# A change to a kernel

A Trainium2 kernel in Tile. Each change is traced through the code before it is run; then its result is given, and at the end why.

## The inputs

From the reference program:

~~~python
kernel_name = 'mk_adj_preln_d4_adj_256_8db07b'
~~~

The reference program's inputs, by name, type and shape:

~~~text
x: float32 [128, 64, 256]
adj: float32 [64, 64]
L0_gnn_Wg0: float32 [256, 256]
L0_gnn_bg0: float32 [256]
L0_gnn_Wg1: float32 [256, 256]
L0_gnn_bg1: float32 [256]
L0_gnn_Wih: float32 [4, 1024, 256]
L0_gnn_Whh: float32 [4, 1024, 256]
L0_gnn_bih: float32 [4, 1024]
L0_gnn_bhh: float32 [4, 1024]
L1_gnn_W_lin: float32 [256, 256]
L1_gnn_W_val: float32 [256, 256]
L1_gnn_a: float32 [4, 64]
L1_gnn_W_out: float32 [256, 256]
L1_gnn_src: int32 [512]
L1_gnn_dst: int32 [512]
L2_gnn_W1: float32 [512, 256]
L2_gnn_b1: float32 [512]
L2_gnn_g1: float32 [512]
L2_gnn_be1: float32 [512]
L2_gnn_W2: float32 [256, 512]
L2_gnn_b2: float32 [256]
L2_gnn_g2: float32 [256]
L2_gnn_be2: float32 [256]
L3_gnn_W: float32 [256, 256]
L3_gnn_a: float32 [512, 1]
~~~

## The kernel

This version passes the check below. Parts that the changes do not touch are left out, as marked.

~~~python
from contextlib import ExitStack
from itertools import chain
import concourse.bass as bass
import concourse.tile as tile
from concourse import mybir
from concourse.masks import make_identity
from concourse._compat import with_exitstack
F32 = mybir.dt.float32
BF16 = mybir.dt.bfloat16
F32R = mybir.dt.float32r
I32 = mybir.dt.int32
AF = mybir.ActivationFunctionType
ALU = mybir.AluOpType
AX = mybir.AxisListType
P = 128
T = 64
D = 256
HEADS = 4
E = 512
NE = E // P
MAX_SKIP = 4
NEG = -1.0e30
CHUNK = 512
UNIT = 1024
GROUP = 2048
@with_exitstack
def gnn_stack_kernel(ctx: ExitStack, tc: tile.TileContext, a: dict, out: bass.AP):
    nc = tc.nc
    NTOK = out.shape[0]
    NCH = NTOK // CHUNK
    NGR = NTOK // GROUP
    const = ctx.enter_context(tc.tile_pool(name="const", bufs=1))
    dram = ctx.enter_context(tc.tile_pool(name="dram", bufs=1, space=bass.MemoryType.DRAM))
    stat = ctx.enter_context(tc.tile_pool(name="stat", bufs=4))
    hpool = ctx.enter_context(tc.tile_pool(name="hpool", bufs=2))
    psums = {"banks": None}
    def bank():
        return psums["now"].tile([P, 512], F32, tag="bank", name="bank", bufs=psums["banks"])
    def pair_bank():
# ... lines 40 to 45 stand in the diff
    def token_tiles(ap, n=0):
        return ap[n * CHUNK : (n + 1) * CHUNK, :].rearrange("(i p) d -> p i d", p=P)
    bdA = const.tile([P, P], F32, tag="bdA", name="bdA")
    adj2 = const.tile([P, T], F32, tag="adj2", name="adj2")
    adjT2 = const.tile([P, T], F32, tag="adjT2", name="adjT2")
    nc.vector.memset(bdA, 0.0)
    ident = const.tile([P, P], F32, tag="ident", name="ident")
    make_identity(nc, ident)
    eps = const.tile([P, 1], F32, tag="eps", name="eps")
    nc.vector.memset(eps, 1e-5)
    def late(ins):
        tc.keep_in_program_order(ins)
    half_power = const.tile([P, 4], F32, tag="half_power", name="half_power")
    nc.gpsimd.memset(half_power, -0.5)
    class Norm:
        def __init__(self, xt, root_on_scalar=False, keep=late):
            self.xt, self.root_on_scalar, self.keep, self.h = xt, root_on_scalar, keep, None
            self.st = stat.tile([P, 4, 6], F32, tag="ln_st", name="ln_st")
            self.mv = stat.tile([P, 4, 2], F32, tag="ln_mv", name="ln_mv")
        def stats(self, i):
            self.keep(nc.vector.bn_stats(self.st[:, i, :], self.xt[:, i, :]))
            self.keep(nc.vector.bn_aggr(self.mv[:, i, :], self.st[:, i, :]))
        def roots(self):
            mv = self.mv
            rs = self.rs = stat.tile([P, 4], F32, tag="ln_rs", name="ln_rs")
            nm = self.nm = stat.tile([P, 4], F32, tag="ln_nm", name="ln_nm")
            if self.root_on_scalar:
                nc.scalar.activation(rs, mv[:, :, 1], AF.Sqrt, bias=eps)
                nc.vector.reciprocal(rs, rs)
                nc.vector.scalar_tensor_tensor(nm, mv[:, :, 0], -1.0, rs, ALU.mult, ALU.mult)
            else:
                nc.gpsimd.tensor_scalar(rs, mv[:, :, 1], 1e-5, None, ALU.add)
                nc.gpsimd.tensor_tensor(rs, rs, half_power, ALU.pow)
                nc.gpsimd.tensor_tensor(nm, mv[:, :, 0], rs, ALU.mult)
                nc.gpsimd.tensor_scalar(nm, nm, -1.0, None, ALU.mult)
        def scaled(self, i):
            if self.h is None:
                self.h = hpool.tile([P, 4, D], F32, tag="h", name="h")
            self.keep(
                nc.scalar.activation(
                    self.h[:, i, :],
                    self.xt[:, i, :],
                    AF.Relu,
                    bias=self.nm[:, i : i + 1],
                    scale=self.rs[:, i : i + 1],
                )
            )
        def placed(self, i):
            if self.h is None:
                self.h = hpool.tile([P, 4, D], F32, tag="h", name="h")
            self.keep(
                nc.gpsimd.tensor_scalar(
                    self.h[:, i, :],
                    self.xt[:, i, :],
                    self.rs[:, i : i + 1],
                    self.nm[:, i : i + 1],
                    ALU.mult,
# ... lines 103 to 111 stand in the diff
            return self.h
    def quarter_sums(v, s):
        a11, a12, a21, a22 = v[:, 0, :, 0, :], v[:, 1, :, 0, :], v[:, 0, :, 1, :], v[:, 1, :, 1, :]
        for o, x, y, op in (
            (s[:, 0], a21, a22, ALU.add),
            (s[:, 1], s[:, 0], a11, ALU.subtract),
            (s[:, 2], a12, s[:, 1], ALU.subtract),
            (a21, a11, a21, ALU.subtract),
        ):
            nc.gpsimd.tensor_tensor(o, x, y, op)
        return {1: a11, 2: a12, 3: s[:, 2], 4: a22, 5: s[:, 0], 6: s[:, 1], 7: a21}
    def aggregate(h, bd, dst):
        for c in range(2):
            p = bank()
            for i in range(4):
                mm(p[:, i * P : (i + 1) * P], h[:, i, c * P : (c + 1) * P], bd)
            nc.vector.tensor_copy(dst[:, c, :], p)
    def transpose_features(h, dst, ip, keep=None):
        p = bank()
        for i2 in range(2):
            for c in range(2):
                k = (i2 * 2 + c) * P
                ins = nc.tensor.transpose(p[:, k : k + P], h[:, 2 * ip + i2, c * P : (c + 1) * P], ident)
                if keep and k == 0:
                    keep(ins)
        nc.scalar.activation(
            dst[:, :, ip * 256 : (ip + 1) * 256].rearrange("p c (i t) -> p i c t", i=2),
            p.rearrange("p (i c t) -> p i c t", i=2, c=2),
            AF.Relu,
        )
    def add_transposed(xt, i0, src, col):
        p = bank()
        for i2 in range(2):
            for c in range(2):
                k = (i2 * 2 + c) * P
                ins = nc.tensor.transpose(
                    p[:, k : k + P], src[:, c, col + i2 * P : col + (i2 + 1) * P], ident
# ... lines 149 to 164 left out
    def late_tables():
        with ExitStack() as setup:
            s2 = setup.enter_context(tc.tile_pool(name="s2", bufs=1, side="right"))
# ... lines 168 to 175 left out
            for h in range(2):
                r = slice(h * T, (h + 1) * T)
                nc.vector.tensor_copy(eye[r, :], ident[r, r])
# ... lines 179 to 182 left out
            nc.vector.tensor_tensor(anT, adjT2, eye, ALU.add)
            yield
            deg = s2.tile([P, 3], F32, tag="deg", name="deg")
            diag = s2.tile([P, T], F32, tag="diag", name="diag")
            nc.vector.tensor_tensor(diag, an, eye, ALU.mult)
            nc.vector.tensor_reduce(deg[:, 0:1], anT, AX.X, ALU.add)
            nc.vector.tensor_reduce(deg[:, 1:2], an, AX.X, ALU.add)
            nc.vector.tensor_reduce(deg[:, 2:3], diag, AX.X, ALU.add)
# ... lines 191 to 201 left out
            p = bank()
            mm(p[:, :T], dinv_b[:T, :], ident[:T, :T])
# ... lines 204 to 208 left out
            p = bank()
            for c in range(2):
                for k in range(2):
                    mm(
# ... lines 213 to 238 left out
    def edge_tables():
        with ExitStack() as setup:
            s1 = setup.enter_context(tc.tile_pool(name="s1", bufs=1, side="right"))
            def wide(tag, dtype=F32):
                return s1.tile([P, E], dtype, tag=tag, name=tag)
            acol = s1.tile([P, 2], F32, tag="acol", name="acol")
            nc.sync.dma_start(out=acol, in_=a["a1"])
            ahalf = s1.tile([P, 2], F32, tag="ahalf", name="ahalf")
            for h in range(HEADS):
                for c in range(2):
                    at = h % 2 * T + c * 32
                    nc.sync.dma_start(
                        out=ahalf[32 * h : 32 * h + 32, c : c + 1], in_=a["a1"][at : at + 32, h // 2 : h // 2 + 1]
                    )
            src_i = wide("wide0", I32)
            nc.sync.dma_start(out=src_i, in_=a["src"].partition_broadcast(P))
            ecol_i = s1.tile([P, 2, NE], I32, tag="ecol_i", name="ecol_i")
            for k, name in enumerate(("src", "dst")):
                nc.sync.dma_start(out=ecol_i[:, k, :], in_=a[f"{name}_col"])
            iota_i = wide("wide1", I32)
            iota = wide("iota")
            nc.gpsimd.iota(iota_i, pattern=[[1, E]], base=0, channel_multiplier=0)
            node_i = s1.tile([P, 1], I32, tag="node_i", name="node_i")
            for h in range(2):
                nc.gpsimd.iota(node_i[h * T : (h + 1) * T, :], pattern=[[1, 1]], base=0, channel_multiplier=1)
            index_i = s1.tile([P, NE], I32, tag="index_i", name="index_i")
            nc.gpsimd.iota(index_i, pattern=[[P, NE]], base=0, channel_multiplier=1)
            yield
            nc.vector.memset(afield, 0.0)
            nc.vector.memset(keep, 0.0)
            sign = s1.tile([P, 2], F32, tag="sign", name="sign")
            nc.vector.tensor_scalar(sign, ahalf, 0.0, 2.0, ALU.is_ge, ALU.mult)
            nc.vector.tensor_scalar(sign, sign, -1.0, None, ALU.add)
            nc.vector.tensor_tensor(fold, sign[:, 0:1], sign[:, 1:2], ALU.mult)
            for h in range(HEADS):
                r = slice(32 * h, 32 * h + 32)
                nc.vector.tensor_copy(afield[r, 32 + h : 33 + h], sign[r, 1:2])
            yield
            wlin = s1.tile([P, 2, D], F32, tag="wlin", name="wlin")
            nc.sync.dma_start(out=wlin, in_=a["W_linT"])
# ... lines 279 to 288 stand in the diff
            signed = s1.tile([P, 2, D], F32, tag="signed", name="signed")
            wq = s1.tile([P, 2, D + HEADS], F32, tag="wq", name="wq")
            nc.vector.tensor_tensor(signed, wlin, arow.unsqueeze(1).to_broadcast([P, 2, D]), ALU.mult)
            nc.vector.tensor_reduce(
                wq[:, :, D:], signed.rearrange("p k (h d) -> p k h d", h=HEADS), AX.X, ALU.add
            )
            yield
            nc.vector.tensor_scalar(wq[:, :, D:], wq[:, :, D:], 0.25, None, ALU.mult)
            nc.scalar.activation(arow, arow, AF.Abs)
            for k in range(2):
                nc.vector.tensor_tensor(
                    wq[:, k, :D].rearrange("p (c h j) -> p h c j", c=2, h=HEADS),
                    wlin[:, k, :].rearrange("p (h c j) -> p h c j", c=2, h=HEADS),
                    arow.rearrange("p (h c j) -> p h c j", c=2, h=HEADS),
                    ALU.mult,
                )
            nc.sync.dma_start(out=wq_mem, in_=wq)
            node = s1.tile([P, 1], F32, tag="node", name="node")
            nc.vector.tensor_copy(node, node_i)
            yield
            nc.vector.tensor_copy(iota, iota_i)
            key_b = wide("wide2")
            nc.vector.tensor_copy(key_b, src_i)
            yield
            nc.vector.scalar_tensor_tensor(key_b, key_b, float(E), iota, ALU.mult, ALU.add)
            ecol = s1.tile([P, 2, NE], F32, tag="ecol", name="ecol")
            nc.vector.tensor_copy(ecol, ecol_i)
            index = s1.tile([P, NE], F32, tag="index", name="index")
            nc.vector.tensor_copy(index, index_i)
            key = s1.tile([P, NE], F32, tag="key", name="key")
            nc.vector.scalar_tensor_tensor(key, ecol[:, 0, :], float(E), index, ALU.mult, ALU.add)
            yield
            for k in range(NF):
                nc.sync.dma_start(
                    out=fields1[k].rearrange("(p r) c -> p (r c)", p=P).rearrange("p (k c) -> p k c", c=256),
                    in_=keep[:, :256].unsqueeze(1).to_broadcast([P, FIELD * T // P // 256, 256]),
# ... lines 325 to 338 left out
            for k, end in enumerate((src, dst)):
# ... lines 340 to 342 left out
                p = bank()
                for ec in range(NE):
                    mm(p, spread[:, ec, :], moved[:, ec, :], ec == 0, ec == NE - 1)
# ... lines 346 to 351 left out
            p = bank()
            for ec in range(NE):
                nc.tensor.transpose(p[:, ec * P : (ec + 1) * P], both[:, ec * P : (ec + 1) * P], ident)
# ... lines 355 to 392 left out
            p = bank()
            mm(p[:T, :], adj2[:T, :], src[:T, :])
# ... lines 395 to 397 left out
            p = bank()
            mm(p, ones[:T, :], dst[:T, :])
# ... lines 400 to 404 left out
    w0 = l0out.enter_context(tc.tile_pool(name="w0", bufs=1, side="right"))
    with ExitStack() as l0:
# ... lines 407 to 431 left out
        bias = w0.tile([P, MAX_SKIP, 8], F32, tag="bias", name="bias")
        bias2 = w0.tile([P, MAX_SKIP, 8], F32, tag="bias2", name="bias2")
        ones = w0.tile([P, P], F32, tag="ones", name="ones")
        nc.vector.memset(ones, 1.0)
        weights = {}
        with ExitStack() as conv:
            psums["now"] = conv.enter_context(
                tc.tile_pool(name="psum0", bufs=8, space=bass.MemoryType.PSUM, reuse_waits="tile")
            )
            def cpool(name, bufs):
                return conv.enter_context(tc.tile_pool(name=name, bufs=bufs, reuse_waits="tile"))
            xin = cpool("xin", 4)
            g0 = cpool("g0", 5)
            wc = cpool("wc", 1)
            hop = cpool("hop", 3)
            def load_x(n):
                xt = xin.tile([P, 4, D], F32, tag="xin", name="xin")
                nc.sync.dma_start(out=xt, in_=token_tiles(a["x"], n))
                return xt
            coming = {0: xin.tile([P, 4, D], F32, tag="xin", name="xin")}
            first_x = token_tiles(a["x"], 0)
            for i in range(4):
                nc.sync.dma_start(out=coming[0][:, i, :], in_=first_x[:, i, :])
            for src_, dst_ in (("adjT", adjT2), ("adj", adj2)):
                for h in range(2):
                    nc.scalar.dma_start(out=dst_[h * T : (h + 1) * T, :], in_=a[src_])
            coming[1] = load_x(1)
            wg0 = wc.tile([P, 2, D], F32, tag="wg0", name="wg0")
            nc.sync.dma_start(out=wg0, in_=a["Wg0"])
            bg0 = wc.tile([P, 2], F32, tag="bg0", name="bg0")
            nc.scalar.dma_start(out=bg0, in_=a["bg0"])
            wg1 = wc.tile([P, 2, D], F32, tag="wg1", name="wg1")
            nc.sync.dma_start(out=wg1, in_=a["Wg1"])
            bg1 = wc.tile([P, D], F32, tag="bg1", name="bg1")
            nc.scalar.dma_start(out=bg1, in_=a["bg1"].partition_broadcast(P))
            for n in (2, 3):
                coming[n] = load_x(n)
            nc.sync.dma_start(out=bias, in_=a["bih"])
            nc.sync.dma_start(out=bias2, in_=a["bhh"])
# ... lines 471 to 483 stand in the diff
                aggT = g0.tile([P, 2, CHUNK], F32, tag="aggT", name="aggT")
                h1T = g0.tile([P, 2, CHUNK], F32, tag="h1T", name="h1T")
                aggregate(h, bdA, aggT)
                yield
                for c in range(2):
                    p = bank()
                    for k in range(2):
                        mm(p, wg0[:, k, c * P : (c + 1) * P], aggT[:, k, :], k == 0, k == 1)
                    nc.vector.scalar_tensor_tensor(
                        h1T[:, c, :].rearrange("p (b t) -> p b t", t=T),
                        rsum_b,
                        bg0[:, c : c + 1],
                        p.rearrange("p (b t) -> p b t", t=T),
                        ALU.mult,
                        ALU.add,
                    )
                    nc.scalar.activation(h1T[:, c, :], h1T[:, c, :], AF.Relu)
                yield
                z = aggT.rearrange("p c t -> p (c t)").rearrange("p (i d) -> p i d", i=4)
                for ip in range(2):
                    p = bank()
                    for i2 in range(2):
                        i = 2 * ip + i2
                        for k in range(2):
                            mm(
                                p[:, i2 * D : (i2 + 1) * D],
                                h1T[:, k, i * P : (i + 1) * P],
                                wg1[:, k, :],
                                k == 0,
                                k == 1,
                            )
                    nc.vector.tensor_tensor(
                        z[:, 2 * ip : 2 * ip + 2, :],
                        p.rearrange("p (i d) -> p i d", i=2),
                        bg1.unsqueeze(1).to_broadcast([P, 2, D]),
                        ALU.add,
                    )
                yield
                if n < NCH // 2:
                    col = n % 2 * CHUNK
                    dst = hTs0[n // 4][:, n % 4 // 2, :, col : col + CHUNK]
                else:
                    dst = hop.tile([P, 2, CHUNK], F32, tag="hop", name="hop")
                for c in range(2):
                    p = bank()
                    for i in range(4):
                        mm(p[:, i * P : (i + 1) * P], z[:, i, c * P : (c + 1) * P], bdA)
                    nc.scalar.activation(dst[:, c, :], p, AF.Relu)
                if n >= NCH // 2:
                    nc.sync.dma_start(out=hmem[n], in_=dst)
            tables = chain(edge_tables(), late_tables())
            under_way = []
# ... lines 536 to 542 stand in the diff
                        next(tables, None)
# ... lines 544 to 550 stand in the diff
            tc.tile_pool(name="psuml", bufs=1, space=bass.MemoryType.PSUM, reuse_waits="tile")
        )
        psums["now"], psums["banks"] = psl, 2
        def lpool(name, bufs):
            return l0.enter_context(tc.tile_pool(name=name, bufs=bufs, reuse_waits="tile"))
        NMAX = 16 * (T // 3)
        xop = lpool("xop", 2)
        hop = lpool("hop2", 2)
        cp = lpool("cp", 2)
        gp = lpool("gp", 8)
        xres = l0out.enter_context(
            tc.tile_pool(name="xres", bufs=4, side="right", reuse_waits="tile")
        )
        class Step:
            def __init__(self, phase, w, g, b0, nb, t, state):
                self.phase, self.w, self.g, self.b0, self.nb, self.t, self.state = phase, w, g, b0, nb, t, state
                self.nw = T // w
                self.N = nb * self.nw
                self.hq = hTs0[g % 2].rearrange("p u k t -> p (u k) t")
                self.gates = (0, 2, 1, 3) if t else (0, 2, 3)
                self.act = {}
            def nodes(self, blocks, s):
                c0 = self.b0 * T
                if self.w == 3:
                    v = self.hq[:, blocks, c0 : c0 + self.nb * T].rearrange("p q (b t) -> p q b t", t=T)
                    return v[:, :, :, s : s + 61 : 3]
                return self.hq[:, blocks, c0 + s : c0 + self.nb * T - self.w + s + 1 : self.w]
            def as_nodes(self, ap):
                return ap.rearrange("p q (b n) -> p q b n", n=self.nw) if self.w == 3 else ap
            def prepare(self, beside):
                N, t = self.N, self.t
                apart = beside is not None and beside.t == 0 and beside.w > 1
                if apart and self.w > 2 and t == 0:
                    apart = False
                x = xop.tile([P, 7 * NMAX], F32, tag="x", name="xop")
                if self.w == 1:
# ... lines 587 to 626 left out
            def new_gate(self, q):
                N = self.N
                if self.w == 1:
                    ts = [gp.tile([P, 4 * NMAX], F32, tag="gate", name="gate")[:, : 2 * N] for _ in range(2)]
# ... lines 631 to 639 left out
            def func(self, q, out, in_, j):
                nc.scalar.activation(
# ... lines 642 to 644 left out
                    bias=bias[:, self.w - 1, 2 * q + j : 2 * q + j + 1],
                )
            def gate(self, q):
                N = self.N
                pa = psl.tile([P, 512], F32, tag="pa", name="pa", bufs=3)
                pb = psl.tile([P, 512], F32, tag="bank", name="pb", bufs=2)
# ... lines 651 to 732 left out
        def group_out(g, c):
            for u in range(2):
                n = 4 * g + 2 * u + c
                xt = residual.pop(n)
                for ip in range(2):
                    add_transposed(xt, 2 * ip, hTs0[g % 2][:, u], c * CHUNK + ip * 256)
# ... lines 739 to 744 left out
        def first_norms1(norms):
            for step in range(8):
                if step < 4:
                    for i in range(2):
                        norms[step // 2].stats(step % 2 * 2 + i)
# ... lines 750 to 767 left out
        for slot in range(len(tasks) + 2):
            new = tasks[slot] if slot < len(tasks) else None
            if slot == len(tasks):
                for _ in norm_steps:
# ... lines 772 to 774 left out
                for ip in range(2):
                    transpose_features(norms1[0].h, first_hT, ip, late)
            if new:
                step = steps[new[0]]
                one = step.gate(new[1])
                next(one)
            if len(flight) > 1:
                old = flight.pop(0)
                next(old[1], None)
                next(flight[-1][1])
            elif flight and not new:
                old = flight.pop(0)
# ... lines 787 to 791 left out
            if new:
                next(one)
                flight.append((new, one))
                at, k = new[0], new[2]
                while outs and outs[0][0] <= slot:
                    group_out(*outs.pop(0)[1:])
# ... lines 798 to 804 left out
            while later and later[0][0] <= slot:
                _, kind, n = later.pop(0)
                residual[n] = fetch_x(n)
            next(norm_steps, None)
            while later_weights and later_weights[0][0] <= slot:
                _, ph = later_weights.pop(0)
                weights["ih", ph] = Weights("ih", phases[ph], late)
            if old:
                (at, q, k), step = old[0], steps[old[0][0]]
                if k == len(step.gates) - 1:
                    if at + 1 == len(steps) or steps[at + 1].phase != step.phase:
                        phase_over(step.phase)
                    if step.phase == len(phases) - 1 and step.t == 1 and step.g == NGR - 1:
# ... lines 818 to 820 left out
                        for n in range(2):
                            xt = flat[:, n, :].rearrange("p (i d) -> p i d", i=4)
                            nc.sync.dma_start(out=xt, in_=xa[n])
                            norms1[n] = Norm(xt)
# ... lines 825 to 827 left out
        last_outs = [(g, c) for _, g, c in outs]
    psums["banks"] = None
    with ExitStack() as l1:
# ... lines 831 to 861 left out
        hTs, queries, values, scores, waiting = {}, {}, {}, {}, []
        sums_of, values_bank = {}, [None]
        vec, w12t = {}, {}
        def layer2_weights():
            w12 = ctx.enter_context(tc.tile_pool(name="w12", bufs=1, side="right"))
            w1T = w12.tile([P, 2, 512], F32, tag="w1T", name="w1T")
            nc.sync.dma_start(out=w1T, in_=a["W1T"])
# ... lines 869 to 871 left out
            w1Q = quarter_sums(w1T.rearrange("p k (q j m) -> p k q j m", q=2, j=2), w1S)
# ... lines 873 to 877 left out
            w12t.update(w1T=w1T, w2T=w2T, w1Q=w1Q, x_rs=x_rs, x_nm=x_nm)
        def sums1(m, tiles):
            if m >= NCH:
                return
            if m not in norms1:
                norms1[m] = Norm(coming1.pop(m))
            for i in tiles:
                norms1[m].stats(i)
            if tiles[-1] == 3:
                norms1[m].roots()
        def turn1(m):
# ... lines 889 to 891 left out
            for ip in range(2):
                transpose_features(norms1[m].h, hTs[m], ip, late)
        def project(it):
# ... lines 895 to 898 left out
            p = bank()
            if not i % 2:
                values_bank[0] = bank()
# ... lines 902 to 923 left out
            if i == 3 and n < NCH - KEPT:
                nc.gpsimd.dma_start(out=xv_mem[n], in_=values.pop(n))
# ... lines 926 to 948 left out
        def score(q, lrs):
            g, i = q // 8, q % 8
            if i == 0:
                scores[g] = bank()
# ... lines 953 to 963 left out
        def linear_part(g):
            s = sums_of.pop(g)
# ... lines 966 to 972 left out
        def edge_softmax(g):
# ... lines 974 to 999 left out
            p = bank()
            for ec in range(NE):
                ins = nc.tensor.transpose(p[:, ec * P : (ec + 1) * P], e[:, ec * P : (ec + 1) * P], ident)
# ... lines 1003 to 1061 left out
        def fetch(n):
            if n in values:
                xv = values.pop(n)
# ... lines 1065 to 1094 left out
        def weigh(n):
            xv, att = fetched.pop(n), turned.pop(n)
# ... lines 1097 to 1118 left out
        def put_out(n, yT, halves=(0, 1)):
            xt = fetched_x[n]
            for b in halves:
                p = bank()
# ... lines 1123 to 1154 left out
        def step_behind():
            while behind:
# ... lines 1157 to 1159 left out
                except StopIteration:
                    behind.pop(0)
# ... lines 1162 to 1169 left out
        def values_of(n, hold=False):
            one = (n, *weigh(n))
            if n == 6:
                step_behind()
                put_out(*split.pop(), (1,))
# ... lines 1175 to 1183 left out
            if n == 5:
                split.extend(weighed)
                put_out(*weighed.pop(), (0,))
# ... lines 1187 to 1191 left out
            weighed.append(one)
            if not hold:
                for _ in range(2 if n > 6 else 4):
                    if unnormed:
                        sums(*unnormed.pop(0), 7 <= n < 11)
        def flush_stores():
            while stores:
                m, xt = stores.pop()
                nc.sync.dma_start(out=xb[m], in_=xt)
        def flush_values():
            if weighed:
                put_out(*weighed.pop())
        split = []
        def next_score():
            q, lrs = waiting.pop(0)
# ... lines 1207 to 1210 left out
        def edges(q):
# ... lines 1212 to 1226 left out
            if last_outs:
                group_out(*last_outs.pop(0))
# ... lines 1229 to 1248 left out
        for q in range(NT // 2):
# ... lines 1250 to 1256 left out
            for _ in range(4 if last_one else 0):
# ... lines 1258 to 1262 left out
        def scale_x(n, xt, keep=late):
            h2[n] = hpool.tile([P, 4, D], F32, tag="h", name="h")
            for i in range(4):
                keep(
                    nc.scalar.activation(
# ... lines 1268 to 1270 left out
                        bias=w12t["x_nm"][:, n, i : i + 1],
# ... lines 1272 to 1274 left out
        for n in range(4, NCH):
            if n == 4:
                for _ in range(7):
# ... lines 1278 to 1282 left out
            if n - 10 in first_x2:
                scale_x(n - 10, first_x2.pop(n - 10))
# ... lines 1285 to 1287 left out
        while unnormed:
            sums(*unnormed.pop(0))
    l01.close()
    w1T, w2T, w1Q, x_rs, x_nm = (w12t[k] for k in ("w1T", "w2T", "w1Q", "x_rs", "x_nm"))
    with ExitStack() as l2:
# ... lines 1293 to 1296 left out
        xin2 = pool2("xin2", 4)
        def load_x2(n):
            xt = xin2.tile([P, 4, D], F32, tag="xin2", name="xin2")
            nc.sync.dma_start(out=xt, in_=xb[n])
            return xt
        class Fold:
            def __init__(self, stats, parts, bias, gamma, beta, tag):
                self.stats, self.vecs = stats, (bias, gamma, beta)
                for name, width in (("mv", 2), ("scale", 1), ("shift", 1), ("mean", 1)):
                    shape = [P, parts, 2] if width == 2 else [P, parts]
                    setattr(self, name, w2p.tile(shape, F32, tag=name + tag, name=name + tag))
            def sums(self, r, keep):
                for m in range(r.start, r.stop):
                    keep(
                        nc.vector.bn_aggr(
                            self.mv[:, m, :], self.stats[:, m, :, :].rearrange("p n s -> p (n s)")
                        )
                    )
            def of(self, r, summed=False, keep=late):
                if not summed:
                    self.sums(r, keep)
                bias, gamma, beta = (v[:, r] for v in self.vecs)
                scale, mean, shift = self.scale[:, r], self.mean[:, r], self.shift[:, r]
                keep(nc.scalar.activation(scale, self.mv[:, r, 1], AF.Sqrt, bias=eps))
                keep(nc.vector.tensor_tensor(mean, self.mv[:, r, 0], bias, ALU.add))
                keep(nc.vector.tensor_tensor(mean, bias, mean, ALU.subtract))
# ... lines 1323 to 1332 left out
        hs = [
            [hsp.tile([P, 2, CHUNK], F32, tag="hs", name=f"h{n}_{k}") for k in range(2)]
            for n in range(NCH)
        ]
        with ExitStack() as dense2:
# ... lines 1338 to 1342 left out
            def product(parts, targets):
                first_one = True
                for i, (lhs, x, last_one) in enumerate(parts):
# ... lines 1346 to 1352 left out
                    targets = [(k, p, False) for k, p, _ in targets]
            def quarters(parts, dst, ready, split=False):
                pa = ps2.tile([P, 512], F32, tag="pa", name="pa", bufs=3)
                pb = ps2.tile([P, 512], F32, tag="bank", name="pb", bufs=2)
# ... lines 1357 to 1395 left out
            with ExitStack() as first_dense:
                sides1 = first_dense.enter_context(tc.tile_pool(name="sides1", bufs=2, reuse_waits="tile"))
                def aggregated(n):
# ... lines 1399 to 1405 left out
                    h = h2.pop(n)
                    for c in range(2):
                        p = bank()
                        for i in range(4):
                            mm(p[:, i * P : (i + 1) * P], h[:, i, c * P : (c + 1) * P], bdH)
# ... lines 1411 to 1424 left out
                scale_x(2, coming2.pop(2))
                aggregated(1)
                scale_x(3, coming2.pop(3))
# ... lines 1428 to 1431 left out
                for slot, (pr, m2) in enumerate(tasks):
# ... lines 1433 to 1435 left out
                    one = first_layer(pr, m2)
                    next(one)
                    if flight:
                        next(flight[-1])
                    if len(flight) > 1:
                        next(flight.pop(0), None)
                    if n + 3 < NCH:
                        coming2[n + 3] = load_x2(n + 3)
                    if n + 1 < NCH:
                        scale_x(n + 1, coming2.pop(n + 1))
                    if n < NCH:
                        aggregated(n)
                    next(one)
                    flight.append(one)
                def relu(pr, kb, us=(0, 1)):
                    for u in us:
                        for k in range(2):
                            m = 2 * kb + k
                            v = hs[2 * pr + u][kb][:, k, :]
                            nc.scalar.activation(
# ... lines 1456 to 1458 left out
                                bias=fold1.shift[:, m : m + 1],
                                scale=fold1.scale[:, m : m + 1],
                            )
                early = xin2.tile([P, 2, CHUNK], F32, tag="xin2", name="early")
# ... lines 1463 to 1471 left out
                next(flight.pop(0), None)
                relu(0, 0, (1,))
                begin(0)
                next(flight.pop(0), None)
# ... lines 1476 to 1518 left out
            for pr in range(2, NP):
# ... lines 1520 to 1523 left out
                one = second_layer(pr, False)
                next(one)
                next(flight[-1])
                next(flight.pop(0), None)
                next(one)
                flight.append(one)
            next(flight[-1])
            next(flight.pop(0), None)
            next(flight.pop(0), None)
# ... lines 1533 to 1552 left out
        def first_norm():
# ... lines 1554 to 1559 left out
            h = norms[0] = as_tokens(v)
            hT = t2.tile([P, 2, CHUNK], F32, tag="aggT2", name="hT3")
            hT3[0] = hT
            for ip in range(2):
                r = slice(ip * 256, (ip + 1) * 256)
                late(nc.vector.tensor_scalar(
                    o[:, 0, r], v[:, 0, r], scale2[:, 0:1], shift2[:, 0:1], ALU.mult, ALU.add
                ))
                late(nc.scalar.activation(
                    o[:, 1, r], v[:, 1, r], AF.Identity, bias=shift2[:, 1:2], scale=scale2[:, 1:2]
                ))
            def add(ip):
                p = bank()
                for i in range(2):
                    for c in range(2):
                        k = (2 * ip + i) * P
                        ins = nc.tensor.transpose(
                            p[:, (2 * i + c) * P : (2 * i + c + 1) * P], o[:, c, k : k + P], ident
                        )
                        if i + c == 0:
                            late(ins)
                flat = xt[:, 2 * ip : 2 * ip + 2, :].rearrange("p i d -> p (i d)")
                late(nc.vector.tensor_tensor(flat, p, flat, ALU.add))
            def sums(ip):
                i2 = slice(2 * ip, 2 * ip + 2)
                for i in (2 * ip, 2 * ip + 1):
                    late(nc.vector.bn_stats(st[:, i, :], xt[:, i, :]))
                    late(nc.vector.bn_aggr(mv[:, i, :], st[:, i, :]))
                late(nc.scalar.activation(rs[:, i2], mv[:, i2, 1], AF.Sqrt, bias=eps))
            def root(ip):
                i2 = slice(2 * ip, 2 * ip + 2)
                late(nc.vector.reciprocal(rs[:, i2], rs[:, i2]))
                late(nc.vector.scalar_tensor_tensor(
                    nm[:, i2], mv[:, i2, 0], -1.0, rs[:, i2], ALU.mult, ALU.mult
                ))
                for i in (2 * ip, 2 * ip + 1):
# ... lines 1596 to 1601 stand in the diff
            root(0)
            sums(1)
            root(1)
# ... lines 1605 to 1610 stand in the diff
                        ins = nc.tensor.transpose(
                            p[:, (2 * i + c) * P : (2 * i + c + 1) * P],
                            h[:, 2 * ip + i, c * P : (c + 1) * P],
                            ident,
                        )
                        if i + c == 0:
                            late(ins)
                late(nc.scalar.activation(
                    hT[:, :, ip * 256 : (ip + 1) * 256].rearrange("p c (i t) -> p i c t", i=2),
                    p.rearrange("p (i c t) -> p i c t", i=2, c=2),
                    AF.Relu,
                ))
                yield
        os3 = {}
        def scale_o(n):
            half = (0, 1) if n % 2 == 0 else (1, 0)
            o = os3[n] = xin2.tile([P, 2, CHUNK], F32, tag="xin2", name="o")
            v = hs[n][0]
            for c in range(2 if n else 0):
                late(nc.gpsimd.tensor_scalar(
                    o[:, c, :], v[:, half[c], :], scale2[:, c : c + 1], shift2[:, c : c + 1], ALU.mult, ALU.add
                ))
        def second_norm(n):
            xt, v = xts[n], hs[n][0]
            o = os3.pop(n)
            p = pair_bank()
            for i in range(4):
                for c in range(2):
                    k = (i % 2 * 2 + c) * P
                    ins = nc.tensor.transpose(p[:, i // 2, k : k + P], o[:, c, i * P : (i + 1) * P], ident)
                    if i + c == 0:
                        late(ins)
            flat = xt.rearrange("p i d -> p (i d)")
            keep = late
            late(nc.vector.tensor_tensor(flat, p.rearrange("p b d -> p (b d)"), flat, ALU.add))
            yield
# ... lines 1647 to 1654 left out
            if n < 3:
                keep(nc.scalar.activation(rs, mv[:, :, 1], AF.Sqrt, bias=eps))
# ... lines 1657 to 1664 left out
            for i in range(4):
# ... lines 1666 to 1669 left out
                else:
                    nc.scalar.activation(
                        h[:, i, :], xt[:, i, :], AF.Identity, bias=nm[:, i : i + 1], scale=rs[:, i : i + 1]
                    )
        def features(n):
            h = norms.pop(n)
            p = pair_bank()
            for i in range(4):
                for c in range(2):
                    k = i % 2 * 2 * P + c * P
                    ins = nc.tensor.transpose(p[:, i // 2, k : k + P], h[:, i, c * P : (c + 1) * P], ident)
# ... lines 1681 to 1689 left out
        def project3(n, tiles):
# ... lines 1691 to 1693 left out
            for i in tiles:
                p = bank()
                for k in range(2):
                    mm(
# ... lines 1698 to 1705 left out
        def spread(n):
            wh = att3[n][0]
            hT3.pop(n)
# ... lines 1709 to 1715 left out
        def dense_scores(n):
            wh, across = att3[n][0], spreads.pop(n)
            p = bank()
# ... lines 1719 to 1731 left out
            for i in range(4):
                nc.scalar.activation(
                    e[:, i, :], e[:, i, :], AF.Exp, bias=nmx[:, i : i + 1], accum_out=den[:, i : i + 1]
# ... lines 1735 to 1737 left out
        def turn(n):
            e = att3[n][1]
            p = bank()
            for i in range(4):
                ins = nc.tensor.transpose(p[:T, i * P : (i + 1) * P], e[:, i, :], ident)
                if not i:
                    late(ins)
            f = att3[n][1] = fields[n % 2]
            for h in range(2):
                r = slice(h * T, (h + 1) * T)
                late((nc.scalar.copy if h else nc.vector.tensor_copy)(
                    f[r, :, r], p[:T, :].rearrange("p (i j) -> p i j", i=4)[:, :, r]
                ))
        def dense_values(n):
            wh, f, den = att3.pop(n)
            xt = xts.pop(n)
            p = pair_bank()
            for i in range(4):
                ins = nc.tensor.matmul(
                    p[:, i // 2, i % 2 * D : (i % 2 + 1) * D], f[:, i, :], wh[:, i, :D], start=True, stop=True
                )
                if not i:
                    late(ins)
            for i in range(4):
                nc.vector.scalar_tensor_tensor(
                    xt[:, i, :],
                    p[:, i // 2, i % 2 * D : (i % 2 + 1) * D],
                    den[:, i : i + 1],
                    xt[:, i, :],
                    ALU.mult,
                    ALU.add,
                )
                if n == NCH - 1 and i % 2:
                    nc.sync.dma_start(
                        out=token_tiles(out, n)[:, i - 1 : i + 1, :], in_=xt[:, i - 1 : i + 1, :]
                    )
            if n < NCH - 1:
# ... lines 1775 to 1784 stand in the diff
        for _ in start:
            pass
# ... lines 1787 to 1800 stand in the diff
        run(second_norm(3))
        scale_o(5)
        coming = second_norm(4)
        next(coming)
        for n in range(1, NCH + 2):
            if n + 5 < NCH:
                fetch(n + 5)
# ... lines 1808 to 1815 stand in the diff
                project3(n, (0, 1, 2, 3))
                spread(n)
# ... lines 1818 to 1823 stand in the diff
                coming = second_norm(n + 4)
                next(coming)
def _laid_out(i):
    import numpy as np
    def rows(w):
        return w.reshape(-1, 128, w.shape[-1]).transpose(1, 0, 2)
    def column(v):
        return v.reshape(-1, 128).T
    def gates(w):
        return w.transpose(0, 2, 1).reshape(4, 2, 128, 1024).transpose(2, 0, 1, 3)
    i = {k: np.asarray(v) for k, v in i.items()}
    l0, l1, l2, l3 = ({k[7:]: v for k, v in i.items() if k.startswith(f"L{n}_")} for n in range(4))
    laid = {
        "x": i["x"].reshape(-1, 256),
        "adj": i["adj"],
        "adjT": i["adj"].T,
        "Wg0": rows(l0["Wg0"]),
        "Wg1": rows(l0["Wg1"]),
        "bg0": column(l0["bg0"]),
        "bg1": l0["bg1"],
        "WihT": gates(l0["Wih"]),
        "WhhT": gates(l0["Whh"]),
        "bih": l0["bih"].reshape(4, 8, 128).transpose(2, 0, 1),
        "bhh": l0["bhh"].reshape(4, 8, 128).transpose(2, 0, 1),
        "W_linT": rows(l1["W_lin"].T),
        "W_valT": rows(l1["W_val"].T),
        "W_outT": rows(l1["W_out"].T),
        "a1": column(l1["a"]),
        "src": l1["src"],
        "dst": l1["dst"],
        "src_col": column(l1["src"]),
        "dst_col": column(l1["dst"]),
        "W1T": rows(l2["W1"].T),
        "W2T": rows(l2["W2"].T),
        "W3": rows(l3["W"]),
        "W3T": rows(l3["W"].T),
# ... lines 1860 to 1864 left out
def kernel(**inputs):
# ... lines 1866 to 1871 left out
    for name, v in laid.items():
        arrays[f"in_{name}"] = v
        args[name] = nc.dram_tensor(
            f"in_{name}", v.shape, mybir.dt.from_np(v.dtype), kind="ExternalInput"
        ).ap()
    shape = np.shape(inputs["x"])
    out = nc.dram_tensor("out_x", laid["x"].shape, F32, kind="ExternalOutput").ap()
# ... lines 1879 to 1881 left out
    return np.asarray(r.results[0]["out_x"]).reshape(shape)
~~~

## The check

Each version is built for the chip and then run in the instruction-level simulator with its race detector on. The run must end, and the outputs must be finite and agree with the reference within bounds. A version can fail by a data race, a semaphore race, a deadlock, NaN or inf, wrong values, a read of memory that it has not written, or a refusal by the build. The simulator fills memory that was never written with NaN and refuses most reads of bytes that still belong to an earlier tile. Tile gives a tile its slot at its first write; tiles of one tag take their slots in the order in which the code first writes them, while other ready work may be reordered; a deadlock over slots is found when the kernel is built.

## Change 1, to the kernel above

~~~diff
--- before.py
+++ after.py
@@ -40,6 +40,10 @@
         return psums["now"].tile([P, 2, 512], F32, tag="pair", name="pair", bufs=2)
     def mm(o, lhsT, rhs, start=True, stop=True):
         nc.tensor.matmul(o, lhsT, rhs, start=start, stop=stop)
+    def turn_over(lhsT, rhs, times):
+        p = bank()
+        for _ in range(times):
+            late(nc.tensor.matmul(p[:, : rhs.shape[-1]], lhsT, rhs, start=True, stop=True))
     xa = [dram.tile([P, 4, D], F32, tag=f"xa{n}", name=f"xa{n}") for n in range(NCH)]
     xv_mem = [dram.tile([P, 4, D], F32, tag=f"xv{n}", name=f"xv{n}") for n in range(NCH)]
     xb = [dram.tile([P, 4, D], F32, tag=f"xb{n}", name=f"xb{n}") for n in range(NCH)]
@@ -103,9 +107,7 @@
                     ALU.add,
                 )
             )
-        def all(self):
-            for i in range(4):
-                self.stats(i)
+        def finished(self):
             self.roots()
             for i in range(4):
                 self.scaled(i)
@@ -279,10 +281,11 @@
             diag = s1.tile([P, 2, P], F32, tag="diag_a", name="diag_a")
             for c in range(2):
                 nc.vector.tensor_scalar(diag[:, c, :], ident, acol[:, c : c + 1], None, ALU.mult)
-            yield
+            for _ in range(4):
+                yield
             p = bank()
             for c in range(2):
-                mm(p[:, c * P : (c + 1) * P], ones, diag[:, c, :])
+                late(nc.tensor.matmul(p[:, c * P : (c + 1) * P], ones, diag[:, c, :], start=True, stop=True))
             arow = s1.tile([P, D], F32, tag="arow", name="arow")
             nc.scalar.copy(arow, p[:, :D])
             yield
@@ -471,13 +474,20 @@
             for h in range(2):
                 r = slice(h * T, (h + 1) * T)
                 nc.gpsimd.tensor_copy(bdA[r, r], adjT2[r, :])
+            turn_over(ones, ones, 4)
             rsum = wc.tile([P, T], F32, tag="rsum", name="rsum")
             p = bank()
-            mm(p[:, :T], ones[:T, :], adjT2[:T, :])
+            late(nc.tensor.matmul(p[:, :T], ones[:T, :], adjT2[:T, :], start=True, stop=True))
+            turn_over(ones, ones, 8)
             nc.vector.tensor_copy(rsum, p[:, :T])
             rsum_b = rsum.unsqueeze(1).to_broadcast([P, 8, T])
             def graph_convolutions(n):
-                h = Norm(coming.pop(n), True).all()
+                norm = Norm(coming.pop(n), True)
+                for i in range(4):
+                    norm.stats(i)
+                    if n == 1 and i == 1:
+                        yield
+                h = norm.finished()
                 if 4 <= n + 3 < NCH:
                     coming[n + 3] = load_x(n + 3)
                 yield
@@ -536,7 +546,10 @@
             for n in range(NCH + 4):
                 if n < NCH:
                     under_way.append(graph_convolutions(n))
-                for one in under_way[-1:] + under_way[:-1] if n < NCH else list(under_way):
+                turns = under_way[-1:] + under_way[:-1] if n < NCH else list(under_way)
+                if n == 1:
+                    turns += under_way[-1:]
+                for one in turns:
                     if next(one, 0) == 0:
                         under_way.remove(one)
                     if n >= 3:
@@ -544,7 +557,7 @@
                 if n == 2:
                     weights["ih", 0], weights["ih", 1] = Weights("ih", 1), Weights("ih", 2)
                     weights["hh", 1] = Weights("hh", 2)
-                    nc.vector.tensor_tensor(bias, bias, bias2, ALU.add)
+                    late(nc.vector.tensor_tensor(bias, bias, bias2, ALU.add))
             for _ in tables:
                 pass
         psl = l0.enter_context(
@@ -1596,6 +1609,7 @@
                     late(nc.scalar.activation(
                         h[:, i, :], xt[:, i, :], AF.Identity, bias=nm[:, i : i + 1], scale=rs[:, i : i + 1]
                     ))
+            turn_over(ident, w1T[:, 0, :], 4)
             add(0)
             sums(0)
             add(1)
@@ -1605,6 +1619,7 @@
             yield
             norms.pop(0)
             for ip in range(2):
+                turn_over(ident, w1T[:, 0, : 256 if ip else 512], 1 if ip else 2)
                 p = bank()
                 for i in range(2):
                     for c in range(2):
@@ -1775,10 +1790,11 @@
                 nc.sync.dma_start(out=token_tiles(out, n), in_=xt)
         for n in range(4):
             fetch(n)
-        for n in range(3):
+        for n in range(4):
             scale_o(n)
         start = first_norm()
         next(start)
+        scale_o(4)
         second = second_norm(1)
         next(second)
         next(second)
@@ -1787,14 +1803,12 @@
         project3(0, (0, 1))
         for _ in second:
             pass
-        scale_o(3)
         def run(stage):
             for _ in stage:
                 pass
         for n in (4, 5):
             fetch(n)
         run(second_norm(2))
-        scale_o(4)
         project3(0, (2, 3))
         spread(0)
         features(1)
@@ -1808,8 +1822,6 @@
             if n <= NCH:
                 dense_scores(n - 1)
             next(coming, None)
-            if n >= 2:
-                dense_values(n - 2)
             if n + 1 < NCH:
                 features(n + 1)
             if n < NCH:
@@ -1818,6 +1830,8 @@
             run(coming)
             if n + 5 < NCH:
                 scale_o(n + 5)
+            if n >= 2:
+                dense_values(n - 2)
             if n <= NCH:
                 turn(n - 1)
             if n + 4 < NCH:
~~~

### Trace

1. The hunks, in order.
- H1: new `turn_over`, which takes one `bank()` tile and writes it with `times` matmuls that nothing reads.
- H2: `Norm.all` becomes `finished`, without the stats loop.
- H3: three more yields in `edge_tables`; the `ones` × `diag` matmul is wrapped in `late`.
- H4: two `turn_over(ones, ones, …)` around the `rsum` matmul; stats move into `graph_convolutions`, with one extra yield for n=1.
- H5: an extra turn at n=1; `late` on the bias add.
- H6: `turn_over(ident, w1T…)` in `first_norm`, three calls.
- H7: `scale_o(3)` and `scale_o(4)` move earlier; tag `xin2`, 4 slots.
- H8: `dense_values(n - 2)` moves after `scale_o(n + 5)`.

2. Operands of `turn_over`.
- `ones` is [128,128] fp32, set by `nc.vector.memset(ones, 1.0)` before the conv block. The output is `p[:, :128]`.
- `w1T[:, 0, :]` is [128,512] fp32, so the output has 512 columns, exactly one bank. The Trainium skill, "PSUM — Partial Sum Buffer", gives 512 fp32 as the limit for one matmul. The 256-column slice is smaller.
- `w1T` sits in `w12`, entered on `ctx`, so it is still open, and a DMA wrote it. `quarter_sums` overwrites the `a21` quarter in place with finite values.
- Each matmul has `start=True` and runs on its own tile, so no open accumulation group loses its bits.
- `late` is defined after `turn_over` but before any call, so the name resolves.

3. PSUM slots for the dummy tiles. `psum0` has 8 slots. The first `turn_over` tile, the `rsum` tile `p` and the second `turn_over` tile are 3 of the 8. `tensor_copy(rsum, p[:, :T])` depends only on the matmul into `p`. A dummy tile's only accessors are its own matmuls, so its release needs no other engine. In `first_norm` each dummy comes before the `bank()` of `add(0)` or of the transposes, and frees itself on TensorE. The bank count there is in left-out lines. Even one slot would rotate, provided earlier tiles drain.

4. Generator turns (H4, H5).
- n=0: gc(0) runs stats and `finished`, then yields.
- n=1: `turns` = [gc1, gc0, gc1]. gc1 runs stats 0 and 1 and yields, gc0 aggregates, gc1 runs stats 2 and 3 and `finished`, then yields.
- After n=1, gc1 stands at the same point as before, so n≥2 is unchanged. `under_way[-1:] + under_way[:-1]` is a new list, so `+=` leaves `under_way` alone. Tag `h` has 2 slots, held by h0 and h1, and aggregate(h0) is written before h1.

5. Tables (H3). Three more yields delay the rest of `edge_tables` and `late_tables` by three `next` calls. `for _ in tables: pass` drains what remains before `psum0` closes. The printed convolution reads `bdA`, `rsum`, `wg0`, `wg1` and the biases, and none of these comes from the tables. The bias add's first printed reader is `Step.func`, written later, so the read-after-write edge holds.

6. Tag `xin2` (H7). The pool is `xin2 = pool2("xin2", 4)`, and `scale_o` takes `xin2.tile([P, 2, CHUNK], …, tag="xin2", name="o")`. The write loop is `range(2 if n else 0)`, so `scale_o(0)` writes nothing. o0 is first written inside `first_norm`.
- New write order: o1, o2, o3 on GpSimd, then o0 in `next(start)`, then o4.
- o1, o2, o3 and o0 fill the 4 slots. They need the earlier `xin2` tiles freed, whose readers precede this section.
- o4 needs a fifth. o0's readers are the transposes of `add(0)` and `add(1)`, both before the first `yield`, so they are written before `scale_o(4)`. They depend on nothing later.
- Is `fetch` also on this tag? The last phase's `fetch` is left out. If it were, `fetch(0..3)` would fill all 4 slots, and o1, written before o0, would need a fifth while xt0 waits on o0 in `add`. The passing version would then deadlock, so `xts` use another tag.

7. Which slot does o4 take? If slots come from the free set, o4 takes o0's slot after `add(1)`. If they rotate in first-write order, o4 takes o1's slot, whose readers are the transposes in `second_norm(1)`, written after `scale_o(4)`. Does that form a cycle?
- o4's write is a `late` GpSimd instruction. The transposes of o1 need o1 and a `pair_bank()`, the first of them is `late` too, behind the transposes of `add(1)` on TensorE, and they come before the first `yield` of `second_norm`.
- They need no GpSimd work written after `scale_o(4)`. GpSimd would only stall until TensorE finishes them, and the first-norm transposes of `h` follow them in code.
- A cycle would arise only if `late` orders across engines. The Trainium skill does not say what `keep_in_program_order` binds.
- If slots rotate in `tile()` order, o4 follows o0 and the matter closes. Slots are given at first write from a free pool, which makes o0's slot the expected one.

8. Inputs of the moved calls. `scale_o(3)` and `scale_o(4)` read `hs[3][0]`, `hs[4][0]`, `scale2` and `shift2`, finished by the second dense layer before `scale_o(1)`. For n=3 and n=4, `as_tokens(v)` reuses `hs[n][0]` as h(n) only in `second_norm(n)`, which follows `scale_o(n)` in both orders. `scale_o(5)` still follows `run(second_norm(3))`, when o0 to o3 have been read.

9. `dense_values` moved (H8). New trip order: fetch(n+5), dense_scores(n−1), next(coming), features(n+1), project3(n), spread(n), run(coming), scale_o(n+5), dense_values(n−2), turn(n−1), then second_norm(n+4) up to its first yield.
- `fields`: n=2 reads fields[0] and `turn(1)` writes fields[1]. At n=3, dense_values(1) reads fields[1] and `turn(2)` writes fields[0], after its reader at n=2. The last trip, n=NCH+1, runs dense_values(NCH−1) only.
- `xts`: fetch(n+5) preceded dense_values(n−2) before as well, so 8 tiles are live at most in both versions.
- `wh`: project3(n) now writes wh(n) while wh(n−2) and wh(n−1) are unread by dense_values. That makes 3 live tiles where 2 sufficed. With 2 slots, the evacuation of project3(2) would wait on dense_values(0), whose first matmul is `late` and written afterwards. The pool's `bufs` is in left-out lines (1533 to 1552, 1691 to 1693).
- `den` and `e`: dense_scores(n−1) still precedes dense_values(n−2), so their counts stay the same.
- `pair` tag, 2 slots: at n=2, the pair from second_norm(5) was already read by its add before its first yield. features(3) and dense_values(0) then take pairs in turn, each drained by its own trip.

10. Weighing. No printed line shows a race, an unwritten read, an illegal operand or a changed value. Two deadlock risks remain possible but not shown: the third live `wh` tile, whose slot count is left out, and the slot for o4. The riskiest new access that can be traced is the write of o4 by `scale_o(4)`. It is closed by `add(1)` standing before the first `yield` of `first_norm`, which frees o0 without later work. The version is expected to pass, and a deadlock found at build is the likeliest failure otherwise.

Verdict before the run: it passes the check (chance of passing: 70 in 100).

### Result

The version passed the check. It also gave the right result on a Trainium2 chip.

## Why change 1 passed

A near version deadlocked:

~~~text
DeadlockException: Deadlock detected!
Tile o_11974 (needed by I-11993, InstActivation from kernel.py::1581) is waiting for a slot of tag 'xin2' of pool 'xin2' (bufs=4); all of that tag's slots are held by o_11975, o_11978, o_11981, o_11984.
If the tiles on a line above must be live at the same time, raise bufs= for their tag or give some of them another tag.
  line 1892, in kernel: with tile.TileContext(nc) as tc:
~~~

From that version to this one:

~~~diff
--- before.py
+++ after.py
@@ -1791,8 +1791,9 @@
         for n in range(4):
             fetch(n)
-        for n in range(5):
+        for n in range(4):
             scale_o(n)
         start = first_norm()
         next(start)
+        scale_o(4)
         second = second_norm(1)
         next(second)
~~~

The tightest place is tag `xin2`, made by `xin2 = pool2("xin2", 4)`. The deciding rule comes from the check: a tile gets its slot at its first write, and tiles of one tag are first written in code order. `scale_o(0)` creates its `o` but writes nothing, because of `range(2 if n else 0)`. That tile is first written inside `first_norm`.

Here `range(4)` writes the `o` tiles of n=1, 2, 3, and `next(start)` writes that of n=0, the fourth slot. Its only readers are the transposes of `add(0)` and `add(1)`, which stand before the first `yield`. `scale_o(4)`, placed after `next(start)`, can therefore take a slot that frees without later work.

The near version's `range(5)` writes four tiles, n=1 to 4, ahead of it. The message shows `o_11974` waiting for an `xin2` slot, all four held by `o_11975`, `o_11978`, `o_11981` and `o_11984`. These are likely the tile of n=0, written by `late(nc.scalar.activation(o[:, 1, r], ...))`, and those of n=1 to 4. The holders' readers stand in `second_norm`, written after `first_norm`, and likely wait behind its `late` instructions. The message does not print that edge.

The trace in hindsight. Step 6 decided it: o1, o2, o3 and o0 fill the four slots, and o0's readers precede `scale_o(4)`. The near version breaks exactly that order.

Step 9's count, "8 tiles are live at most", holds by the printed calls: trip n=1 runs `fetch(6)` and trip n=2 runs `fetch(7)` before `dense_values(0)`, which gives 0 to 7, eight tiles. 

Step 3 (bank count), step 6 (tag of `fetch`) and step 9 (slots for `wh`) rested on left-out lines. The pass settles that three live `wh` tiles build, and that step 7's feared cycle over o4's slot does not form.

To carry over. When calls that fill tiles of one pool tag move earlier, count the tiles in first-write order against `bufs`, including a tile created early but written later. Check that the first tile beyond `bufs` follows a holder whose readers are all written before it.
